# A change to a kernel

A Trainium2 kernel in Tile for eight cores. Each change is traced through the code before it is run; then its result is given, and at the end why.

## The inputs

From the reference program:

~~~python
kernel_name = 'mk_xattn_ffn_d1_seqx_r8_9e0a65'
~~~

The reference program's inputs, by name, type and shape, before any split over the cores:

~~~text
x: bfloat16 [32, 56, 256]
ctx_1024: bfloat16 [32, 1500, 128]
L0_xattn_Wq: bfloat16 [256, 256]
L0_xattn_bq: bfloat16 [256]
L0_xattn_Wk: bfloat16 [128, 256]
L0_xattn_bk: bfloat16 [256]
L0_xattn_Wv: bfloat16 [128, 256]
L0_xattn_bv: bfloat16 [256]
L0_xattn_Wkv_dca: bfloat16 [128, 512]
L0_xattn_bkv_dca: bfloat16 [512]
L0_xattn_qn_w: bfloat16 [16]
L0_xattn_qn_b: bfloat16 [16]
L0_xattn_kn_w: bfloat16 [16]
L0_xattn_kn_b: bfloat16 [16]
L0_xattn_kn_dca_w: bfloat16 [16]
L0_xattn_kn_dca_b: bfloat16 [16]
L0_xattn_Wo: bfloat16 [256, 256]
L0_xattn_bo: bfloat16 [256]
L0_ffn_Wr: bfloat16 [256, 32]
L0_ffn_Wg: bfloat16 [32, 256, 176]
L0_ffn_Wu: bfloat16 [32, 256, 176]
L0_ffn_Wd: bfloat16 [32, 176, 256]
L0_ffn_Wsg: bfloat16 [256, 704]
L0_ffn_Wsu: bfloat16 [256, 704]
L0_ffn_Wsd: bfloat16 [704, 256]
L0_ffn_Wse: bfloat16 [256, 1]
~~~

## The kernel

This version passes the check below. Parts that the changes do not touch are left out, as marked.

~~~python
import numpy as np
import contextlib
import ml_dtypes
import concourse.bass as bass
from concourse import mybir
BF = mybir.dt.bfloat16
F32 = mybir.dt.float32
AF = mybir.ActivationFunctionType
ALU = mybir.AluOpType
AX = mybir.AxisListType
ALL8 = ("core_a", "core_b", "hbm")
G8 = [list(range(8))]
def input_shard_spec():
    return {
        "L0_ffn_Wg": (ALL8, None, None),
        "L0_ffn_Wu": (ALL8, None, None),
        "L0_ffn_Wd": (ALL8, None, None),
    }
def bc(ap, axis, n):
    sh = list(ap.shape)
    sh[axis] = n
    return ap.broadcast_to(sh)
def _consts():
# ... lines 24 to 28 left out
    def put(name, arr):
        nonlocal off
        m = np.zeros((128, arr.shape[1]), np.float32)
        m[: arr.shape[0]] = arr
        cols[name] = (off, arr.shape[1])
        off += arr.shape[1]
        parts.append(m)
    put("ident", np.eye(128))
    blkv = np.zeros((128, 2, 32))
    for hf in range(2):
# ... lines 39 to 47 left out
    rep = np.zeros((32, 2, 128))
    for hf in range(2):
# ... lines 50 to 59 left out
    put("iota", np.tile(np.arange(32)[None, :], (128, 1)))
# ... lines 61 to 63 left out
BOUND_SQ = 225.0
def kernel(tc, ins, outs):
    nc = tc.nc
    V, S, T, P = nc.vector, nc.scalar, nc.tensor, nc.gpsimd
    ET = mybir.EngineType
    W = {k.replace("L0_xattn_", "").replace("L0_ffn_", ""): v for k, v in ins.items()}
    out = outs[0]
    blob, cols, nfirst = _consts()
    NB = blob.shape[1]
# ... lines 73 to 75 left out
    with contextlib.ExitStack() as es:
        cp = es.enter_context(tc.tile_pool(name="cp", bufs=1))
        wp = es.enter_context(tc.tile_pool(name="wp", bufs=2))
        ps_s = es.enter_context(tc.tile_pool(name="ps_s", bufs=2, space=bass.MemoryType.PSUM))
        ps_z = es.enter_context(tc.tile_pool(name="ps_z", bufs=1, space=bass.MemoryType.PSUM))
        ps_w = es.enter_context(tc.tile_pool(name="ps_w", bufs=1, space=bass.MemoryType.PSUM))
        ps_b = es.enter_context(tc.tile_pool(name="ps_b", bufs=1, space=bass.MemoryType.PSUM))
        es.enter_context(tc.manual_schedule(engines={ET.PE, ET.Activation, ET.DVE, ET.SP, ET.Pool}))
        def wps(shape, dt=F32):
            return ps_w.tile(shape, dt, tag="w", name="w")
        def bps_(shape, dt=F32):
            return ps_b.tile(shape, dt, tag="b", name="b")
        def sps(shape, dt=F32):
            return ps_s.tile(shape, dt, tag="s", name="s")
        def mm(out_, lhsT, rhs, start, stop):
            T.matmul(out_, lhsT, rhs, start=start, stop=stop, skip_group_check=True)
        ctx = ins["ctx_1024"]
        xj = ins["x"][:, :, :].rearrange("(i a r) t c -> r a t i c", r=8, a=2)
        xt = cp.tile([128, 2, 256], BF, name="xt")
        C = cp.tile([128, NB], BF, name="C")
        Wq_t = cp.tile([128, 2, 256], BF, name="Wq_t")
        Wcat = cp.tile([128, 4, 256], BF, name="Wcat")
        Wo_t = cp.tile([128, 2, 256], BF, name="Wo_t")
        braw = cp.tile([128, 8], BF, name="braw")
        nvec = cp.tile([128, 4], BF, name="nvec")
        rows = cp.tile([1, 3, 256], BF, name="rows")
        yT = cp.tile([128, 4, 1536], BF, name="yT")
        yd = cp.tile([128, 128], BF, name="yd")
        wl = cp.tile([128, 8], BF, name="wl")
        Wr_t = cp.tile([128, 2, 33], BF, name="Wr_t")
        Wsg = cp.tile([128, 2, 704], BF, name="Wsg")
        Wsu = cp.tile([128, 2, 704], BF, name="Wsu")
        Wsd = cp.tile([88, 8, 256], BF, name="Wsd")
        Wg = cp.tile([128, 4, 2, 176], BF, name="Wg")
        Wu = cp.tile([128, 4, 2, 176], BF, name="Wu")
        Wd = cp.tile([88, 4, 2, 256], BF, name="Wd")
        def cc(name, rows_=128):
            o, n = cols[name]
            return C[0:rows_, o : o + n]
# ... lines 115 to 119 left out
        P.dma_start(out=Wcat[:, 1, :], in_=W["Wv"][:, :])
        pid_a = nc.scalar.partition_id()
        pid_s = nc.sync.partition_id()
        def load_y(j):
            src = ctx[bass.ds(pid_s + 8 * j, 1), :, :].rearrange("a t c -> (a t) c")
            nc.sync.dma_start_transpose(out=yT[:, j, 0:1408], in_=src[0:1408, :])
            nc.sync.dma_start_transpose(out=yT[:, j, 1408:1488], in_=src[1404:1484, :])
# ... lines 127 to 129 left out
        P.dma_start(out=C[:, 0:nfirst], in_=cst_d[:, 0:nfirst])
        P.dma_start(out=Wq_t[:], in_=W["Wq"][:, :].rearrange("(k p) n -> p k n", p=128))
        P.dma_start(out=rows[:, 0, :], in_=W["bq"][:].unsqueeze(0))
        for hf, nm in ((0, "bk"), (1, "bv")):
# ... lines 134 to 137 left out
        eps6 = cp.tile([128, 1], F32, name="eps6")
        V.memset(eps6[:], 1e-6)
        eps5 = cp.tile([128, 1], F32, name="eps5")
        V.memset(eps5[:], 1e-5)
        onesr = cp.tile([1, 128], BF, name="onesr")
        V.memset(onesr[:], 1.0)
        eighth = cp.tile([128, 128], F32, name="eighth")
# ... lines 145 to 147 left out
        def late_loads_1():
            load_y(1)
            nc.sync.dma_start(out=Wcat[:, 2:4, :].rearrange("p a b -> p (a b)"), in_=W["Wkv_dca"][:, :])
            for j in range(4):
                nc.sync.dma_start(out=yd[32 * j : 32 * j + 16, :], in_=ctx[bass.ds(pid_s + 8 * j, 1), 1484:1500, :].rearrange("a t c -> (a t) c"))
            nc.sync.dma_start(out=rows[:, 2, :], in_=W["bkv_dca"][0:256].unsqueeze(0))
        def late_loads_2():
            load_y(2)
            nc.sync.dma_start(out=rows[:, 1, :], in_=W["bo"][:].unsqueeze(0))
            nc.sync.dma_start(out=Wo_t[:], in_=W["Wo"][:, :].rearrange("(k p) n -> p k n", p=128))
            for hf, nm in ((0, "bk"), (1, "bv")):
                b2 = W[nm][:].rearrange("(h two d) -> two h d", two=2, d=16)
                nc.sync.dma_start(out=braw[:, 4 + hf : 5 + hf], in_=b2[1].unsqueeze(2))
            bd = W["bkv_dca"][:].rearrange("(k p) -> p k", p=128)
            nc.sync.dma_start(out=braw[:, 6:8], in_=bd[:, 2:4])
        def late_loads_3():
            load_y(3)
            nc.sync.dma_start(out=C[:, nfirst:], in_=cst_d[:, nfirst:])
            nc.sync.dma_start(out=wl[:], in_=bc(wl_d[bass.ds(pid_s, 1), :], 0, 128))
            nc.sync.dma_start(out=Wr_t[:, :, 0:32], in_=W["Wr"][:, :].rearrange("(k p) n -> p k n", p=128))
            nc.sync.dma_start(out=Wr_t[:, :, 32:33], in_=W["Wse"][:, :].rearrange("(k p) n -> p k n", p=128))
        def late_loads_4():
            for e in range(4):
                nc.sync.dma_start(out=Wg[:, e], in_=W["Wg"][e].rearrange("(k p) n -> p k n", p=128))
                nc.sync.dma_start(out=Wu[:, e], in_=W["Wu"][e].rearrange("(k p) n -> p k n", p=128))
                nc.sync.dma_start(out=Wd[:, e], in_=W["Wd"][e].rearrange("(k p) n -> p k n", p=88))
            nc.sync.dma_start(out=Wsg[:], in_=W["Wsg"][:, :].rearrange("(k p) n -> p k n", p=128))
            nc.sync.dma_start(out=Wsu[:], in_=W["Wsu"][:, :].rearrange("(k p) n -> p k n", p=128))
            nc.sync.dma_start(out=Wsd[:], in_=W["Wsd"][:, :].rearrange("(k p) n -> p k n", p=88))
        nprod = cp.tile([128, 2, 2], F32, name="nprod")
        nsq = cp.tile([128, 2, 2], F32, name="nsq")
        nmax = cp.tile([128, 1], F32, name="nmax")
        flag_i = cp.tile([1, 1], mybir.dt.int32, name="flag_i")
        qab = cp.tile([128, 2, 4], F32, name="qab")
        ffc = cp.tile([128, 1], F32, name="ffc")
        V.tensor_tensor(nprod[:], bc(nvec[:, 0:2].unsqueeze(2), 2, 2), bc(nvec[:, 2:4].unsqueeze(1), 1, 2), ALU.mult)
        V.scalar_tensor_tensor(nsq[:], nprod[:], 1.0 / BOUND_SQ, nprod[:], op0=ALU.mult, op1=ALU.mult)
        for _ in range(2):
# ... lines 186 to 193 left out
        WKm = cp.tile([128, 16, 16], BF, name="WKm")
        WVm = cp.tile([128, 16, 16], BF, name="WVm")
        wc4 = Wcat[:, 0:2, :].rearrange("p a (h two d) -> p (a h) two d", two=2, d=16)
        wmean = cp.tile([128, 16], F32, name="wmean")
        for hf in range(2):
# ... lines 199 to 203 left out
        csc = cp.tile([128, 3], F32, name="csc")
# ... lines 205 to 207 left out
        identf = cp.tile([128, 128], F32, name="identf")
        P.tensor_copy(identf[:], ident)
        Vball = cp.tile([128, 2, 12, 16, 32], BF, name="Vball")
        Vb = [Vball[:, i] for i in range(2)]
        bT = cp.tile([128, 2], F32, name="bT")
        qmask = cp.tile([128, 2, 4, 4], F32, name="qmask")
        st = cp.tile([128, 2, 6], F32, name="qst")
        mv = cp.tile([128, 2, 2], F32, name="qmv")
        rs = cp.tile([128, 2], F32, name="qrs")
        xln = cp.tile([128, 2, 256], BF, name="xln")
        xlT = cp.tile([128, 2, 2, 128], BF, name="xlT")
# ... lines 219 to 227 left out
        qn = cp.tile([128, 2, 16, 16], F32, name="qn")
        QB = [cp.tile([128, 2, 4, 4, 56], BF if m == 0 else F32, name="QB%d" % m) for m in range(2)]
        hmq = cp.tile([128, 2, 2, 16], F32, name="hmq")
        tqs = cp.tile([128, 2, 2, 2, 64], F32, name="tqs")
        def coefs():
            m4 = bc(bc(cc("m4").unsqueeze(1).unsqueeze(1), 1, 2), 2, 4)
            V.tensor_tensor(qmask[:], bc(qab[:].unsqueeze(3), 3, 4), m4, ALU.mult)
        def xl_transpose(J, alloc):
            tp = alloc([128, 2, 128], BF)
            for k in range(2):
                T.transpose(tp[:, k, :], xln[:, J, 128 * k : 128 * k + 128], ident)
            V.tensor_copy(xlT[:, J], tp[:])
        def head_ln_1(dst, src, mm_, n):
            V.reduce_sum(mm_[:, 0], src, axis=AX.X)
            V.tensor_scalar(mm_[:, 0], mm_[:, 0], 1.0 / 16, None, op0=ALU.mult)
            V.tensor_tensor(dst, src, bc(mm_[:, 0].unsqueeze(2), 2, 16), ALU.subtract)
            sq = wp.tile([128, n, 16], F32, tag="hsq", name="hsq", bufs=1)
            S.activation(sq[:], dst, AF.Square)
            return sq
        def head_ln_2(dst, mm_, sq):
            vv = mm_[:, 1]
            V.reduce_sum(vv, sq[:], axis=AX.X)
            S.activation(vv, vv, AF.Ln, bias=eps6[:], scale=1.0 / 16)
            S.activation(vv, vv, AF.Exp, scale=-0.5)
            V.tensor_tensor(dst, dst, bc(vv.unsqueeze(2), 2, 16), ALU.mult)
        def build_q(m, j0, nj, h4, eng, plain=0):
            J = j0 // 2
            src = tqs[:, J, :, j0 % 2 : j0 % 2 + nj, 0:56]
            eng.tensor_scalar(QB[m][:, :, j0 : j0 + nj, h4, :], src, qmask[:, plain, m, h4 : h4 + 1], qmask[:, plain, 2 + m, h4 : h4 + 1], op0=ALU.mult, op1=ALU.add)
        def q_path(J, alloc):
            qps = alloc([128, 16, 16])
# ... lines 259 to 262 left out
            yield
# ... lines 264 to 267 left out
            tq = alloc([128, 2, 128])
# ... lines 269 to 271 left out
            yield
        kst = {}
        def k_alloc(j):
            kst[j] = dict(
                kc=wp.tile([128, 2, 1536], BF, tag="kc", name="kc"),
                sq=wp.tile([128, 2, 1536], BF, tag="sq", name="sq", bufs=1),
                rep=wp.tile([128, 2, 1536], BF, tag="rep", name="rep", bufs=1),
                kn=wp.tile([128, 2, 1536], BF, tag="kn", name="kn"),
            )
        def k_unit(j, c, hf, evac, sqeng, alloc=wps):
            d = kst[j]
            cs = slice(512 * c, 512 * c + 512)
            kp = alloc([128, 512])
            T.matmul(kp[:], WKm[:, 8 * hf : 8 * hf + 8, :].rearrange("p a b -> p (a b)"), yT[:, j, cs], start=True, stop=True)
            kc, sq = d["kc"], d["sq"]
            if evac == "v":
                V.tensor_scalar(kc[:, hf, cs], kp[:], bT[:, hf : hf + 1], None, op0=ALU.add)
            else:
                S.activation(kc[:, hf, cs], kp[:], AF.Identity, bias=bT[:, hf : hf + 1])
            if sqeng == "p":
                P.tensor_tensor(sq[:, hf, cs], kc[:, hf, cs], kc[:, hf, cs], ALU.mult)
            elif sqeng == "v":
                V.tensor_tensor(sq[:, hf, cs], kc[:, hf, cs], kc[:, hf, cs], ALU.mult)
            else:
                S.activation(sq[:, hf, cs], kp[:], AF.Square, bias=bT[:, hf : hf + 1])
        def k_var(j, chunks, alloc=wps):
            d = kst[j]
            o_ = cols["blkv"][0]
            vp = alloc([128, 512])
            d["vp"] = vp
            for hf in range(2):
                for n_, c in enumerate(chunks):
                    mm(vp[32 * n_ : 32 * n_ + 32, :], C[:, o_ + 32 * hf : o_ + 32 * hf + 32], d["sq"][:, hf, 512 * c : 512 * c + 512], hf == 0, hf == 1)
        def k_rstd(j, chunks):
            d = kst[j]
            lnv = wp.tile([96, 512], F32, tag="lnv", name="lnv", bufs=1)
            rstd = wp.tile([96, 512], BF, tag="rstd", name="rstd")
            d["rstd"] = rstd
            r = 32 * len(chunks)
            S.activation(lnv[0:r], d["vp"][0:r], AF.Ln, bias=eps6[0:r, :])
            S.activation(rstd[0:r], lnv[0:r], AF.Exp, scale=-0.5)
        def k_rep(j, chunks):
            d = kst[j]
            for n_, c in enumerate(chunks):
                for hf in range(2):
                    src = d["rstd"][32 * n_ + 8 * hf : 32 * n_ + 8 * hf + 8, :]
                    nc.sync.dma_start(out=d["rep"][:, hf, 512 * c : 512 * c + 512], in_=bc(src.unsqueeze(1), 1, 16))
        def k_mul(j, c, hf, eng):
            d = kst[j]
            cs = slice(512 * c, 512 * c + 512)
            eng.tensor_tensor(d["kn"][:, hf, cs], d["kc"][:, hf, cs], d["rep"][:, hf, cs], ALU.mult)
        def v_unit(j, u, eng="v"):
            vb = Vb[j % 2]
            t = 2 * u
            vp = wps([128, 2, 256])
            for i in range(2):
                T.matmul(vp[:, i, :], yT[:, j, 128 * (t + i) : 128 * (t + i) + 128], WVm[:].rearrange("p a b -> p (a b)"), start=True, stop=True)
            vv = vp[:].rearrange("p u (h d) -> p u h d", d=16)
            if t < 10:
                if eng == "v":
                    V.tensor_copy(vb[:, t : t + 2, :, 0:16], vv)
                else:
                    S.activation(vb[:, t : t + 2, :, 0:16], vv, AF.Copy)
            else:
                V.tensor_copy(vb[:, t, :, 0:16], vv[:, 0])
                V.tensor_scalar(vb[:, t + 1, :, 0:16], vv[:, 1], csc[:, 1:2], None, op0=ALU.mult)
        def vinit(i, lo, hi):
            P.memset(Vb[i][:, lo:hi, :, 16:32], 1.0)
        def vinit_last(i):
            P.tensor_copy(Vb[i][:, 11, :, 16:32], bc(bc(csc[:, 1:2].unsqueeze(2), 1, 16), 2, 16))
        stile, ptile, ztile = {}, {}, {}
        def zt4(j):
            return ztile[j][:, :, 0:224].rearrange("p k (i t) -> p k i t", i=4)
        def qk(j, t):
            s = sps([128, 2, 512])
            stile[j, t] = s
            kn = kst[j]["kn"]
            for hf in range(2):
                for c in range(4):
                    for rg in range(2):
                        r = slice(64 * rg, 64 * rg + 64)
                        mm(s[32 * c : 32 * c + 32, rg, 224 * hf : 224 * hf + 224], kn[r, hf, 128 * t + 32 * c : 128 * t + 32 * c + 32], QB[0][r, hf, j].rearrange("p a b -> p (a b)"), True, True)
        def ex(j, t):
            p = wp.tile([128, 2, 448], BF, tag="p", name="p", bufs=3)
            ptile[j, t] = p
            S.activation(p[:], stile[j, t][:, :, 0:448], AF.Exp)
        def pv(j, t):
            vb, p = Vb[j % 2], ptile[j, t]
            if t == 0:
                ztile[j] = ps_z.tile([128, 2, 512], F32, tag="z", name="z")
            z = ztile[j][:, :, 0:224].rearrange("p k (i t) -> p k i t", i=4)
            for i in range(4):
                rg, hf = i // 2, i % 2
                for kh in range(2):
                    r = slice(64 * kh, 64 * kh + 64)
                    for g in range(4):
                        h_ = hf * 8 + rg * 4 + g
                        mm(z[32 * g : 32 * g + 32, kh, i, :], vb[r, t, h_, :], p[r, rg, 224 * hf + 56 * g : 224 * hf + 56 * g + 56], t == 0 and i == 0, t == 11)
        vd = cp.tile([128, 16, 32], F32, name="vd")
        kd = cp.tile([128, 16, 16], F32, name="kd")
        hmd = cp.tile([128, 2, 16], F32, name="hmd")
        ydT = cp.tile([128, 128], BF, name="ydT")
        kdT = cp.tile([128, 2, 128], F32, name="kdT")
        pd = cp.tile([128, 2, 448], F32, name="pd")
        def dca_prep():
            yp_ = bps_([128, 128], BF)
            T.transpose(yp_[:], yd[:], ident)
            V.tensor_copy(ydT[:], yp_[:])
            P.memset(vd[:, :, 16:32], 1.0)
            yield
            kv = bps_([128, 2, 256])
            mm(kv[:], ydT[:], Wcat[:, 2:4, :], True, False)
            mm(kv[:, 0, :], onesr[0:1, 0:128], rows[:, 2, :], False, True)
            yield
            V.tensor_copy(vd[:, :, 0:16], kv[:, 1, :].rearrange("p (h d) -> p h d", d=16))
            sq_ = head_ln_1(kd[:], kv[:, 0, :].rearrange("p (h d) -> p h d", d=16), hmd, 16)
            yield
            head_ln_2(kd[:], hmd, sq_)
            yield
            kt = bps_([128, 2, 128])
            for k in range(2):
                T.transpose(kt[:, k, :], kd[:, 8 * k : 8 * k + 8, :].rearrange("p a b -> p (a b)"), identf[:])
            V.tensor_copy(kdT[:], kt[:])
            yield
        def dca_qk(rg):
            sd = bps_([128, 448])
            r = slice(64 * rg, 64 * rg + 64)
            for j in range(4):
                for hf in range(2):
                    mm(sd[32 * j : 32 * j + 32, 224 * hf : 224 * hf + 224], kdT[r, hf, 32 * j : 32 * j + 32], QB[1][r, hf, j].rearrange("p a b -> p (a b)"), True, True)
            return sd
        def dca_pv(z, j):
            r = slice(32 * j, 32 * j + 16)
            for i in range(4):
                rg, hf = i // 2, i % 2
                for g in range(4):
                    mm(z[32 * g : 32 * g + 32, i, :], vd[r, hf * 8 + rg * 4 + g, :], pd[r, rg, 224 * hf + 56 * g : 224 * hf + 56 * g + 56], True, True)
        zslow = cp.tile([128, 2, 4, 4, 56], F32, name="zslow")
        zs = cp.tile([128, 2, 4, 128], F32, name="zs")
        cxd = cp.tile([128, 2, 256], F32, name="cxd")
        x1 = cp.tile([128, 2, 256], F32, name="x1")
        def slow_path():
            ones_b = cp.tile([128, 128], BF, name="ones_b")
# ... lines 415 to 427 left out
            m_ = cp.tile([128, 4, 4], F32, name="m_")
            dm = cp.tile([128, 4, 112], BF, name="dm")
            def col_max(src, nj):
                tm = bps_([112, 4, 128])
                for c in range(4):
                    T.transpose(tm[:, c, :], src[:, 112 * c : 112 * c + 112], identf[:])
                if nj == 1:
                    V.reduce_max(m_[0:112, :, 0], tm[:], axis=AX.X)
                else:
                    V.reduce_max(m_[0:112], tm[:].rearrange("p c (j k) -> p c j k", j=4)[:, :, :, 0:16], axis=AX.X)
            def diag_neg(j):
                for c in range(4):
                    V.tensor_scalar(dm[0:112, c, :], ident[0:112, 0:112], m_[0:112, c, j : j + 1], -1.0, op0=ALU.mult, op1=ALU.mult)
# ... lines 441 to 456 left out
            dm2 = cp.tile([128, 2, 4, 112], BF, name="dm2")
# ... lines 458 to 502 left out
        k_alloc(0)
        k_unit(0, 0, 0, "a", "a", wps)
        k_unit(0, 0, 1, "v", "v", sps)
        q0 = q_path(0, bps_)
        next(q0)
        k_var(0, (0,))
        next(q0)
        k_rstd(0, (0,))
        next(q0)
        k_unit(0, 1, 0, "a", "v", sps)
        o_ = cols["rep"][0]
        for hf in range(2):
            rp = sps([128, 512])
            mm(rp[:], C[0:32, o_ + 128 * hf : o_ + 128 * hf + 128], kst[0]["rstd"][0:32, :], True, True)
            V.tensor_tensor(kst[0]["kn"][:, hf, 0:512], kst[0]["kc"][:, hf, 0:512], rp[:], ALU.mult)
        next(q0)
        for h4 in range(4):
            build_q(0, 0, 1, h4, V)
# ... lines 521 to 536 left out
        xBf = cp.tile([128, 2, 256], F32, name="xBf")
        wlo = cp.tile([128, 8, 128], BF, name="wlo")
        wlf = cp.tile([128, 8], F32, name="wlf")
        def chain(*gs):
            for g in gs:
                yield from g
        def q1_steps():
            V.tensor_scalar(xln[:, 1, :], xt[:, 1, :], mv[:, 1, 0:1], rs[:, 1:2], op0=ALU.subtract, op1=ALU.mult)
            yield
            xl_transpose(1, bps_)
            yield
            yield from q_path(1, bps_)
            for h4 in range(4):
                build_q(0, 2, 2, h4, P)
            for h4 in range(4):
                build_q(1, 0, 2, h4, P)
            for h4 in range(4):
                build_q(1, 2, 2, h4, P)
            yield
        def normalise(zsrc, dst, alloc):
            zt = alloc([128, 4, 4, 32])
            for i in range(4):
                T.transpose(zt[:, i].rearrange("p a b -> p (a b)"), zsrc[:, i, :], identf[:])
            yield
            rd = wp.tile([128, 4, 4], F32, tag="rd", name="rd")
            V.reciprocal(rd[:], zt[:, :, :, 16])
            V.tensor_tensor(
                dst.rearrange("p (hf rg g d) -> p rg hf g d", hf=2, rg=2, g=4),
                zt[:, :, :, 0:16].rearrange("p (rg hf) g d -> p rg hf g d", rg=2),
                bc(rd[:].rearrange("p (rg hf) g -> p rg hf g", rg=2).unsqueeze(4), 4, 16),
                ALU.mult,
            )
        def dca_rest():
            for rg in range(2):
                sd = dca_qk(rg)
                yield
                S.activation(pd[:, rg, :], sd[:], AF.Exp)
                yield
            for J in range(2):
                for a in range(2):
                    zd = bps_([128, 4, 56])
                    dca_pv(zd, 2 * J + a)
                    yield
                    V.scalar_tensor_tensor(zs[:, 1, :, 64 * a : 64 * a + 56], zd[:], ffc[:, 0:1], zslow[:, 1, 2 * J + a], op0=ALU.mult, op1=ALU.add)
                yield from normalise(zs[:, 1], cxd[:, J, :], bps_)
                yield
        def bias_steps():
            bvf = cp.tile([128, 2], F32, name="bvf")
            V.tensor_tensor(bvf[:], braw[:, 4:6], braw[:, 6:8], ALU.add)
            bvs = cp.tile([128, 2, 2], BF, name="bvs")
            V.tensor_copy(bvs[:, 0, :], bvf[:])
            V.tensor_tensor(bvs[:, 1, :], bvf[:], bvs[:, 0, :], ALU.subtract)
            yield
            bops = bps_([128, 256])
            for i in range(2):
                for k in range(2):
                    T.matmul(bops[:], bc(bvs[:, i, k : k + 1], 1, 128), Wo_t[:, k, :], start=(k == 0 and i == 0), stop=False)
            T.matmul(bops[:], onesr[0:1, :], rows[:, 1, :], start=False, stop=True)
            yield
            V.tensor_tensor(xBf[:], bc(bops[:].unsqueeze(1), 1, 2), xt[:], ALU.add)
            yield
        def wlo_steps():
            V.tensor_copy(wlf[:], wl[:])
            for r in range(8):
                V.scalar_tensor_tensor(wlo[:, r, :], cc("same"), wlf[:, r : r + 1], cc("cross"), op0=ALU.mult, op1=ALU.add)
                if r % 2:
                    yield
        hb = cp.tile([128, 2, 288], BF, name="hb")
        hf32 = cp.tile([128, 256], F32, name="hf32")
        hTall = cp.tile([128, 2, 2, 128], BF, name="hTall")
        hlT = cp.tile([128, 2, 128], BF, name="hlT")
        sgate = cp.tile([128, 2], F32, name="sgate")
        wfull = cp.tile([128, 32], BF, name="wfull")
        ev = cp.tile([128, 8, 288], BF, name="ev")
        CT = cp.tile([128, 8, 128], BF, name="CT")
        base = cp.tile([128, 32], BF, name="base")
        xeT = cp.tile([128, 2, 128], BF, name="xeT")
        pw = cp.tile([32, 2, 128], BF, name="pw")
        flag2 = cp.tile([1, 1], mybir.dt.int32, name="flag2")
        act = cp.tile([88, 2, 8, 128], BF, name="act")
        am = cp.tile([88, 2, 128], BF, name="am")
        ye = cp.tile([128, 256], BF, name="ye")
        yall = cp.tile([128, 8, 256], BF, name="yall")
        fin = cp.tile([128, 2, 256], BF, name="fin")
        fall = cp.tile([128, 2, 8, 256], BF, name="fall")
        def take_z(j):
            a = j % 2
            dst = zs[:, 0, :, 64 * a : 64 * a + 56]
            V.scalar_tensor_tensor(dst, zt4(j)[:, 0], ffc[:, 0:1], zslow[:, 0, j], op0=ALU.mult, op1=ALU.add)
            V.scalar_tensor_tensor(dst, zt4(j)[:, 1], ffc[:, 0:1], dst, op0=ALU.mult, op1=ALU.add)
        def post(J, alloc):
            cf = wp.tile([128, 256], F32, tag="cf", name="cf", bufs=1)
            yield from normalise(zs[:, 0], cf[:], alloc)
            V.tensor_tensor(cf[:], cf[:], cxd[:, J, :], ALU.add)
            cs_ = wp.tile([128, 2, 256], BF, tag="cs", name="cs", bufs=1)
            V.tensor_copy(cs_[:, 0], cf[:])
            V.tensor_tensor(cs_[:, 1], cf[:], cs_[:, 0], ALU.subtract)
            yield
            ct = alloc([128, 4, 128], BF)
            for k in range(4):
                T.transpose(ct[:, k, :], cs_[:, k // 2, 128 * (k % 2) : 128 * (k % 2) + 128], ident)
            yield
            cT = wp.tile([128, 4, 128], BF, tag="cT", name="cT", bufs=1)
            V.tensor_copy(cT[:], ct[:])
            ap_ = alloc([128, 256])
            for k in range(4):
                T.matmul(ap_[:], cT[:, k, :], Wo_t[:, k % 2, :], start=(k == 0), stop=(k == 3))
            yield
            V.tensor_tensor(x1[:, J, :], ap_[:], xBf[:, J, :], ALU.add)
            st2 = wp.tile([128, 6], F32, tag="st2", name="st2")
            mv2 = wp.tile([128, 2], F32, tag="mv2", name="mv2")
            V.bn_stats(st2[:], x1[:, J, :])
            V.bn_aggr(mv2[:], st2[:])
            yield
            r2 = wp.tile([128, 1], F32, tag="r2", name="r2")
            S.activation(r2[:], mv2[:, 1:2], AF.Ln, bias=eps5[:])
            S.activation(r2[:], r2[:], AF.Exp, scale=-0.5)
            V.tensor_scalar(hb[:, J, 0:256], x1[:, J, :], mv2[:, 0:1], r2[:, 0:1], op0=ALU.subtract, op1=ALU.mult)
            ht = alloc([128, 2, 128], BF)
            for k in range(2):
                T.transpose(ht[:, k, :], hb[:, J, 128 * k : 128 * k + 128], ident)
            V.tensor_scalar(hf32[:], x1[:, J, :], mv2[:, 0:1], r2[:, 0:1], op0=ALU.subtract, op1=ALU.mult)
            V.tensor_copy(hTall[:, J], ht[:])
            yield
        def gate(lcol, J, scale):
            e1 = wp.tile([128, 1], F32, tag="e1", name="e1")
            V.tensor_scalar(e1[:], lcol, -80.0, None, op0=ALU.max)
            S.activation(e1[:], e1[:], AF.Exp, scale=-1.0)
            V.tensor_scalar(e1[:], e1[:], 1.0, 1.0 / scale, op0=ALU.add, op1=ALU.mult)
            V.reciprocal(sgate[:, J : J + 1], e1[:])
        def route(J, alloc):
            hl = wp.tile([128, 256], BF, tag="hl", name="hl", bufs=1)
            V.tensor_tensor(hl[:], hf32[:], hb[:, J, 0:256], ALU.subtract)
            ht = alloc([128, 2, 128], BF)
            for k in range(2):
                T.transpose(ht[:, k, :], hl[:, 128 * k : 128 * k + 128], ident)
            yield
            V.tensor_copy(hlT[:], ht[:])
# ... lines 675 to 677 left out
            for k in range(2):
                T.matmul(lp[:], hlT[:, k, :], Wr_t[:, k, :], start=False, stop=(k == 1))
            yield
            lg = wp.tile([128, 33], F32, tag="lg", name="lg")
            V.tensor_copy(lg[:], lp[:])
            m8 = wp.tile([128, 8], F32, tag="m8", name="m8")
            V.max(m8[:], lg[:, 0:32])
            V.tensor_scalar(hb[:, J, 256:288], lg[:, 0:32], m8[:, 3:4], csc[:, 2:3], op0=ALU.is_ge, op1=ALU.mult)
            with tc.collective(replica_groups=G8, shared_outs=[ev[:]], sems=1) as cl:
                (rsem,) = cl.sems
# ... lines 688 to 690 left out
            nm = wp.tile([128, 2], F32, tag="nm", name="nm")
            V.tensor_scalar(nm[:, 0:1], m8[:, 0:1], -1.0, None, op0=ALU.mult)
            e_ = wp.tile([128, 32], F32, tag="e_", name="e_")
# ... lines 694 to 696 left out
            yield
            V.tensor_tensor(e_[:], e_[:], hb[:, J, 256:288], ALU.mult)
            V.reduce_sum(nm[:, 1:2], e_[:], axis=AX.X)
            V.tensor_scalar(nm[:, 1:2], nm[:, 1:2], 0.5, None, op0=ALU.max)
# ... lines 701 to 703 left out
            yield
            mk = ev[:, :, 256:288]
            mo = wp.tile([128, 9, 4], BF, tag="mo", name="mo")
# ... lines 707 to 709 left out
            ng = wp.tile([128, 8, 4], F32, tag="ng", name="ng")
            V.tensor_scalar(ng[:], mo[:, 0:8, :], -4096.0, 4096.0, op0=ALU.mult, op1=ALU.add)
            yield
            pp = alloc([128, 8, 4])
            mm(pp[:], cc("tri"), mo[:, 0:8, :], True, False)
            for r in range(8):
                mm(pp[:, 0 : r + 1, :], cc("cross"), bc(mo[:, r : r + 1, :], 1, r + 1), False, r == 7 and J == 0)
                if r < 7:
                    mm(pp[:, r + 1 : 8, :], cc("samecross"), bc(mo[:, r : r + 1, :], 1, 7 - r), False, False)
            if J:
                mm(pp[:], cc("onesv"), bc(mo[:, 8:9, :], 1, 8), False, True)
            yield
            V.tensor_tensor(ng[:], ng[:], pp[:], ALU.add)
            sel = wp.tile([128, 32, 32], BF, tag="sel", name="sel", bufs=1)
            V.tensor_tensor(sel[:], bc(ng[:].rearrange("p a b -> p (a b)").unsqueeze(2), 2, 32), bc(cc("iota").unsqueeze(1), 1, 32), ALU.is_equal)
            yield
            pt = alloc([32, 2, 128])
            mm(pt[:, 0, :], hb[:, J, 256:288], cc("tri"), True, False)
            for r in range(8):
                mm(pt[:, 0, :], mk[:, r, :], wlo[:, r, :], False, r == 7 and J == 0)
            if J:
                mm(pt[:, 0, :], base[:], cc("onesv"), False, True)
            mm(pt[:, 1, :], wfull[:], ident, False, True)
            yield
# ... lines 734 to 741 left out
            if J == 0:
                bt = wp.tile([128, 32], F32, tag="bt", name="bt")
# ... lines 744 to 747 left out
                mn = wp.tile([1, 1], F32, tag="mn", name="mn")
# ... lines 749 to 751 left out
        def glu(dst, gp, up, silu):
            n = gp.shape[-1]
            th = wp.tile([88, 512], F32, tag="th", name="th", bufs=2)
            if silu:
                S.activation(th[:, 0:n], gp, AF.Silu)
            else:
                S.activation(th[:, 0:n], gp, AF.Tanh, scale=0.5)
                V.scalar_tensor_tensor(th[:, 0:n], th[:, 0:n], 1.0, gp, op0=ALU.add, op1=ALU.mult)
            V.tensor_tensor(dst, th[:, 0:n], up, ALU.mult)
        def cmat(alloc):
            exm = cc("expand", 32)
            for q in range(2):
                wb = alloc([128, 4, 128])
                for k in range(4):
                    mm(wb[:, k, :], exm[:, 128 * (4 * q + k) : 128 * (4 * q + k) + 128], pw[:, 1, :], True, True)
                yield
                wbs = wp.tile([128, 4, 128], F32, tag="wbs", name="wbs", bufs=1)
                S.activation(wbs[:].rearrange("p a b -> p (a b)"), wb[:].rearrange("p a b -> p (a b)"), AF.Copy)
                pb = alloc([128, 4, 128])
                for k in range(4):
                    mm(pb[:, k, :], exm[:, 128 * (4 * q + k) : 128 * (4 * q + k) + 128], pw[:, 0, :], True, True)
                yield
                V.scalar_tensor_tensor(CT[:, 4 * q : 4 * q + 4, :], pb[:], csc[:, 0:1], wbs[:], op0=ALU.is_equal, op1=ALU.mult)
                yield
        def experts(J, alloc):
            gu = alloc([88, 2, 2, 128])
            for f in range(2):
                for i, w_ in enumerate((Wg, Wu)):
                    for e in range(4):
                        for k in range(2):
                            mm(gu[:, i, f, 32 * e : 32 * e + 32], w_[:, e, k, 88 * f : 88 * f + 88], xeT[:, k, 32 * e : 32 * e + 32], k == 0 and e == 0 and i == 0 and f == 0, k == 1)
                yield
            glu(am[:].rearrange("p a b -> p (a b)"), gu[:, 0].rearrange("p a b -> p (a b)"), gu[:, 1].rearrange("p a b -> p (a b)"), False)
            yield
            yp = alloc([128, 256])
            for f in range(2):
                for e in range(4):
                    mm(yp[32 * e : 32 * e + 32, :], am[:, f, 32 * e : 32 * e + 32], Wd[:, e, f, :], f == 0, f == 1)
            V.tensor_scalar(ye[:], yp[:], 0.5, None, op0=ALU.mult)
            with tc.collective(replica_groups=G8, shared_outs=[yall[:]], sems=1) as cl:
                (rsem,) = cl.sems
                cl.remote_dma_broadcast_einops(yall[:], ye[:], remote_sem=rsem, repeat="R p f -> S p R f")
                cl.wait_inc(rsem, 16, acquire=[yall[:]])
            yield
        def combine(J, alloc):
            cpz = alloc([128, 256])
            for k in range(8):
                T.matmul(cpz[:], CT[:, k, :], yall[:, k, :], start=(k == 0), stop=(k == 7))
            yield
            V.tensor_tensor(x1[:, J, :], cpz[:], x1[:, J, :], ALU.add)
            yield
        def shared_mm(J, f0, nf, gu):
            for i, w_ in enumerate((Wsg, Wsu)):
                for f in range(nf):
                    for k in range(2):
                        mm(gu[0:88, i, 128 * f : 128 * f + 128], w_[:, k, 88 * (f0 + f) : 88 * (f0 + f) + 88], hTall[:, J, k, :], k == 0 and f == 0 and (i == 0 or nf == 4), k == 1)
        def shared_glu(J, f0, nf, gu, silu):
            glu(act[:, J, f0 : f0 + nf, :].rearrange("p a b -> p (a b)"), gu[0:88, 0, 0 : 128 * nf], gu[0:88, 1, 0 : 128 * nf], silu)
        def shared_down(J, alloc):
            sp = alloc([128, 256])
            for f in range(8):
                T.matmul(sp[:], act[:, J, f, :], Wsd[:, f, :], start=(f == 0), stop=(f == 7))
            V.scalar_tensor_tensor(fin[:, J, :], sp[:], sgate[:, J : J + 1], x1[:, J, :], op0=ALU.mult, op1=ALU.add)
        oj = out[:, :, :].rearrange("(i a r) t c -> a i t r c", r=8, a=2)
        def put_out(J):
            with tc.collective(replica_groups=G8, shared_outs=[fall[:, J]], sems=1) as cl:
                (rsem,) = cl.sems
                cl.remote_dma_broadcast_einops(fall[:, J], fin[:, J, :], remote_sem=rsem, repeat="R p f -> S p R f")
                cl.wait_inc(rsem, 16, acquire=[fall[:, J]])
            for a in range(2):
                nc.sync.dma_start(out=oj[a, J], in_=fall[64 * a : 64 * a + 56, J])
        def shared_steps(J, alloc):
            for f0 in range(0, 8, 2):
                gu = alloc([88, 2, 256])
                shared_mm(J, f0, 2, gu)
                yield
                shared_glu(J, f0, 2, gu, False)
                yield
            shared_down(J, alloc)
            yield
        sched = {}
        def at(i, f, *a):
            sched.setdefault(i, []).append((f, a))
        for u in range(6):
            c, hf = 1 + u // 2 if u < 4 else 0, u % 2
            if u < 4:
                at(u // 2, k_mul, 0, c, hf, V)
        for u in range(2, 6):
            at(2 * u - 4, v_unit, 0, u)
        at(1, vinit, 1, 0, 11)
        at(1, vinit_last, 1)
        units = [(c, hf) for c in range(3) for hf in range(2)]
        for j in range(1, 4):
            b0 = 12 * (j - 1)
            at(b0, k_alloc, j)
            for u, (c, hf) in enumerate(units):
                at(b0 + (1 if j == 1 else 0) + u, k_unit, j, c, hf, "vvavva"[u], "p")
                at(b0 + 6 + u, v_unit, j, u)
                at(b0 + 10 + u // 2 + (c > 1) , k_mul, j, c, hf, V)
            at(b0 + 7, k_var, j, (0, 1, 2))
            at(b0 + 7, k_rstd, j, (0, 1, 2))
            at(b0 + 7, k_rep, j, (0, 1, 2))
        at(0, late_loads_2)
        at(4, late_loads_3)
        at(9, late_loads_4)
        at(32, lambda: S.preload_act_table_set("exp_and_others"))
        b1 = chain(q1_steps(), dca_prep(), dca_rest(), bias_steps(), wlo_steps())
        b2 = chain(post(0, bps_), route(0, bps_), cmat(bps_), experts(0, bps_), combine(0, bps_), shared_steps(0, bps_))
        tiles = [(j, t) for j in range(4) for t in range(12)]
        for i, (j, t) in enumerate(tiles):
# ... lines 862 to 870 left out
            for _ in range(2):
                if i >= 3 and next(b1, "end") == "end" and i >= 25:
                    next(b2, None)
        pv(3, 11)
        for _ in b1:
            pass
        S.preload_act_table_set("natural_log_exp_and_others")
        take_z(3)
        c1 = post(1, wps)
        for _ in c1:
            next(b2, None)
        for _ in b2:
            pass
        put_out(0)
        lps = wps([128, 1])
        for k in range(2):
            mm(lps[:], hTall[:, 1, k, :], Wr_t[:, k, 32:33], k == 0, k == 1)
        gate(lps[:], 1, 1.0)
        more = nc.values_load(flag2[0:1, 0:1], engines=[ET.PE, ET.Activation, ET.DVE, ET.Pool], min_val=0, max_val=1)
        with tc.If(more > 0):
            for _ in chain(route(1, wps), cmat(wps), experts(1, wps), combine(1, wps)):
# ... lines 892 to 904 left out
~~~

## The check

Each version is built for the chip and then run in the instruction-level simulator with its race detector on. The run must end, and the outputs must be finite and agree with the reference within bounds. A version can fail by a data race, a semaphore race, a deadlock, NaN or inf, wrong values, a read of memory that it has not written, or a refusal by the build. The simulator fills memory that was never written with NaN and refuses most reads of bytes that still belong to an earlier tile. Tile gives a tile its slot at its first write; tiles of one tag take their slots in the order in which the code first writes them, while other ready work may be reordered; a deadlock over slots is found when the kernel is built.

## Change 1, to the kernel above

~~~diff
--- before.py
+++ after.py
@@ -260,11 +260,12 @@
             for k in range(2):
                 mm(q2, xlT[:, J, k, :], Wq_t[:, k, :], k == 0, False)
             mm(q2, onesr[0:1, :], rows[:, 0, :], False, True)
-            yield
             sq = head_ln_1(qn[:, J], qps[:], hmq[:, J], 16)
             yield
             head_ln_2(qn[:, J], hmq[:, J], sq)
             yield
+            if J:
+                yield
             tq = alloc([128, 2, 128])
             for k in range(2):
                 T.transpose(tq[:, k, :], qn[:, J, 8 * k : 8 * k + 8, :].rearrange("p a b -> p (a b)"), identf[:])
@@ -275,8 +276,6 @@
             kst[j] = dict(
                 kc=wp.tile([128, 2, 1536], BF, tag="kc", name="kc"),
                 sq=wp.tile([128, 2, 1536], BF, tag="sq", name="sq", bufs=1),
-                rep=wp.tile([128, 2, 1536], BF, tag="rep", name="rep", bufs=1),
-                kn=wp.tile([128, 2, 1536], BF, tag="kn", name="kn"),
             )
         def k_unit(j, c, hf, evac, sqeng, alloc=wps):
             d = kst[j]
@@ -312,12 +311,17 @@
             S.activation(rstd[0:r], lnv[0:r], AF.Exp, scale=-0.5)
         def k_rep(j, chunks):
             d = kst[j]
+            d["rep"] = wp.tile([128, 2, 1536], BF, tag="rep", name="rep", bufs=1)
             for n_, c in enumerate(chunks):
                 for hf in range(2):
                     src = d["rstd"][32 * n_ + 8 * hf : 32 * n_ + 8 * hf + 8, :]
                     nc.sync.dma_start(out=d["rep"][:, hf, 512 * c : 512 * c + 512], in_=bc(src.unsqueeze(1), 1, 16))
+        def kn_alloc(j):
+            kst[j]["kn"] = wp.tile([128, 2, 1536], BF, tag="kn", name="kn")
         def k_mul(j, c, hf, eng):
             d = kst[j]
+            if "kn" not in d:
+                kn_alloc(j)
             cs = slice(512 * c, 512 * c + 512)
             eng.tensor_tensor(d["kn"][:, hf, cs], d["kc"][:, hf, cs], d["rep"][:, hf, cs], ALU.mult)
         def v_unit(j, u, eng="v"):
@@ -382,11 +386,11 @@
             kv = bps_([128, 2, 256])
             mm(kv[:], ydT[:], Wcat[:, 2:4, :], True, False)
             mm(kv[:, 0, :], onesr[0:1, 0:128], rows[:, 2, :], False, True)
-            yield
             V.tensor_copy(vd[:, :, 0:16], kv[:, 1, :].rearrange("p (h d) -> p h d", d=16))
             sq_ = head_ln_1(kd[:], kv[:, 0, :].rearrange("p (h d) -> p h d", d=16), hmd, 16)
             yield
             head_ln_2(kd[:], hmd, sq_)
+            yield
             yield
             kt = bps_([128, 2, 128])
             for k in range(2):
@@ -508,9 +512,9 @@
         k_var(0, (0,))
         next(q0)
         k_rstd(0, (0,))
-        next(q0)
         k_unit(0, 1, 0, "a", "v", sps)
         o_ = cols["rep"][0]
+        kn_alloc(0)
         for hf in range(2):
             rp = sps([128, 512])
             mm(rp[:], C[0:32, o_ + 128 * hf : o_ + 128 * hf + 128], kst[0]["rstd"][0:32, :], True, True)
@@ -557,7 +561,6 @@
             zt = alloc([128, 4, 4, 32])
             for i in range(4):
                 T.transpose(zt[:, i].rearrange("p a b -> p (a b)"), zsrc[:, i, :], identf[:])
-            yield
             rd = wp.tile([128, 4, 4], F32, tag="rd", name="rd")
             V.reciprocal(rd[:], zt[:, :, :, 16])
             V.tensor_tensor(
@@ -569,16 +572,16 @@
         def dca_rest():
             for rg in range(2):
                 sd = dca_qk(rg)
-                yield
                 S.activation(pd[:, rg, :], sd[:], AF.Exp)
                 yield
             for J in range(2):
+                zd = bps_([128, 2, 4, 56])
                 for a in range(2):
-                    zd = bps_([128, 4, 56])
-                    dca_pv(zd, 2 * J + a)
-                    yield
-                    V.scalar_tensor_tensor(zs[:, 1, :, 64 * a : 64 * a + 56], zd[:], ffc[:, 0:1], zslow[:, 1, 2 * J + a], op0=ALU.mult, op1=ALU.add)
-                yield from normalise(zs[:, 1], cxd[:, J, :], bps_)
+                    dca_pv(zd[:, a], 2 * J + a)
+                for a in range(2):
+                    V.scalar_tensor_tensor(zs[:, 1, :, 64 * a : 64 * a + 56], zd[:, a], ffc[:, 0:1], zslow[:, 1, 2 * J + a], op0=ALU.mult, op1=ALU.add)
+                yield
+                normalise(zs[:, 1], cxd[:, J, :], bps_)
                 yield
         def bias_steps():
             bvf = cp.tile([128, 2], F32, name="bvf")
@@ -592,7 +595,6 @@
                 for k in range(2):
                     T.matmul(bops[:], bc(bvs[:, i, k : k + 1], 1, 128), Wo_t[:, k, :], start=(k == 0 and i == 0), stop=False)
             T.matmul(bops[:], onesr[0:1, :], rows[:, 1, :], start=False, stop=True)
-            yield
             V.tensor_tensor(xBf[:], bc(bops[:].unsqueeze(1), 1, 2), xt[:], ALU.add)
             yield
         def wlo_steps():
@@ -603,6 +605,7 @@
                     yield
         hb = cp.tile([128, 2, 288], BF, name="hb")
         hf32 = cp.tile([128, 256], F32, name="hf32")
+        hl = cp.tile([128, 256], BF, name="hl")
         hTall = cp.tile([128, 2, 2, 128], BF, name="hTall")
         hlT = cp.tile([128, 2, 128], BF, name="hlT")
         sgate = cp.tile([128, 2], F32, name="sgate")
@@ -626,22 +629,22 @@
             V.scalar_tensor_tensor(dst, zt4(j)[:, 1], ffc[:, 0:1], dst, op0=ALU.mult, op1=ALU.add)
         def post(J, alloc):
             cf = wp.tile([128, 256], F32, tag="cf", name="cf", bufs=1)
-            yield from normalise(zs[:, 0], cf[:], alloc)
+            normalise(zs[:, 0], cf[:], alloc)
             V.tensor_tensor(cf[:], cf[:], cxd[:, J, :], ALU.add)
             cs_ = wp.tile([128, 2, 256], BF, tag="cs", name="cs", bufs=1)
             V.tensor_copy(cs_[:, 0], cf[:])
             V.tensor_tensor(cs_[:, 1], cf[:], cs_[:, 0], ALU.subtract)
             yield
+            yield
             ct = alloc([128, 4, 128], BF)
             for k in range(4):
                 T.transpose(ct[:, k, :], cs_[:, k // 2, 128 * (k % 2) : 128 * (k % 2) + 128], ident)
-            yield
             cT = wp.tile([128, 4, 128], BF, tag="cT", name="cT", bufs=1)
             V.tensor_copy(cT[:], ct[:])
+            yield
             ap_ = alloc([128, 256])
             for k in range(4):
                 T.matmul(ap_[:], cT[:, k, :], Wo_t[:, k % 2, :], start=(k == 0), stop=(k == 3))
-            yield
             V.tensor_tensor(x1[:, J, :], ap_[:], xBf[:, J, :], ALU.add)
             st2 = wp.tile([128, 6], F32, tag="st2", name="st2")
             mv2 = wp.tile([128, 2], F32, tag="mv2", name="mv2")
@@ -652,11 +655,13 @@
             S.activation(r2[:], mv2[:, 1:2], AF.Ln, bias=eps5[:])
             S.activation(r2[:], r2[:], AF.Exp, scale=-0.5)
             V.tensor_scalar(hb[:, J, 0:256], x1[:, J, :], mv2[:, 0:1], r2[:, 0:1], op0=ALU.subtract, op1=ALU.mult)
+            V.tensor_scalar(hf32[:], x1[:, J, :], mv2[:, 0:1], r2[:, 0:1], op0=ALU.subtract, op1=ALU.mult)
+            yield
             ht = alloc([128, 2, 128], BF)
             for k in range(2):
                 T.transpose(ht[:, k, :], hb[:, J, 128 * k : 128 * k + 128], ident)
-            V.tensor_scalar(hf32[:], x1[:, J, :], mv2[:, 0:1], r2[:, 0:1], op0=ALU.subtract, op1=ALU.mult)
             V.tensor_copy(hTall[:, J], ht[:])
+            V.tensor_tensor(hl[:], hf32[:], hb[:, J, 0:256], ALU.subtract)
             yield
         def gate(lcol, J, scale):
             e1 = wp.tile([128, 1], F32, tag="e1", name="e1")
@@ -664,20 +669,17 @@
             S.activation(e1[:], e1[:], AF.Exp, scale=-1.0)
             V.tensor_scalar(e1[:], e1[:], 1.0, 1.0 / scale, op0=ALU.add, op1=ALU.mult)
             V.reciprocal(sgate[:, J : J + 1], e1[:])
-        def route(J, alloc):
-            hl = wp.tile([128, 256], BF, tag="hl", name="hl", bufs=1)
-            V.tensor_tensor(hl[:], hf32[:], hb[:, J, 0:256], ALU.subtract)
+        def choose(J, alloc):
             ht = alloc([128, 2, 128], BF)
             for k in range(2):
                 T.transpose(ht[:, k, :], hl[:, 128 * k : 128 * k + 128], ident)
-            yield
             V.tensor_copy(hlT[:], ht[:])
+            yield
             lp = alloc([128, 33])
             for k in range(2):
                 T.matmul(lp[:], hTall[:, J, k, :], Wr_t[:, k, :], start=(k == 0), stop=False)
             for k in range(2):
                 T.matmul(lp[:], hlT[:, k, :], Wr_t[:, k, :], start=False, stop=(k == 1))
-            yield
             lg = wp.tile([128, 33], F32, tag="lg", name="lg")
             V.tensor_copy(lg[:], lp[:])
             m8 = wp.tile([128, 8], F32, tag="m8", name="m8")
@@ -701,7 +703,7 @@
             V.reciprocal(nm[:, 1:2], nm[:, 1:2])
             V.tensor_scalar(wfull[:], e_[:], nm[:, 1:2], None, op0=ALU.mult)
             yield
-            yield
+        def route(J, alloc):
             mk = ev[:, :, 256:288]
             mo = wp.tile([128, 9, 4], BF, tag="mo", name="mo")
             V.tensor_copy(mo[:, 0:8, :], ev[:, :, bass.ds(pid_v * 4 + 256, 4)])
@@ -718,7 +720,6 @@
                     mm(pp[:, r + 1 : 8, :], cc("samecross"), bc(mo[:, r : r + 1, :], 1, 7 - r), False, False)
             if J:
                 mm(pp[:], cc("onesv"), bc(mo[:, 8:9, :], 1, 8), False, True)
-            yield
             V.tensor_tensor(ng[:], ng[:], pp[:], ALU.add)
             sel = wp.tile([128, 32, 32], BF, tag="sel", name="sel", bufs=1)
             V.tensor_tensor(sel[:], bc(ng[:].rearrange("p a b -> p (a b)").unsqueeze(2), 2, 32), bc(cc("iota").unsqueeze(1), 1, 32), ALU.is_equal)
@@ -730,7 +731,6 @@
             if J:
                 mm(pt[:, 0, :], base[:], cc("onesv"), False, True)
             mm(pt[:, 1, :], wfull[:], ident, False, True)
-            yield
             V.tensor_copy(pw[:], pt[:])
             yield
             for k in range(2):
@@ -764,13 +764,12 @@
                 wb = alloc([128, 4, 128])
                 for k in range(4):
                     mm(wb[:, k, :], exm[:, 128 * (4 * q + k) : 128 * (4 * q + k) + 128], pw[:, 1, :], True, True)
-                yield
                 wbs = wp.tile([128, 4, 128], F32, tag="wbs", name="wbs", bufs=1)
                 S.activation(wbs[:].rearrange("p a b -> p (a b)"), wb[:].rearrange("p a b -> p (a b)"), AF.Copy)
+                yield
                 pb = alloc([128, 4, 128])
                 for k in range(4):
                     mm(pb[:, k, :], exm[:, 128 * (4 * q + k) : 128 * (4 * q + k) + 128], pw[:, 0, :], True, True)
-                yield
                 V.scalar_tensor_tensor(CT[:, 4 * q : 4 * q + 4, :], pb[:], csc[:, 0:1], wbs[:], op0=ALU.is_equal, op1=ALU.mult)
                 yield
         def experts(J, alloc):
@@ -780,7 +779,6 @@
                     for e in range(4):
                         for k in range(2):
                             mm(gu[:, i, f, 32 * e : 32 * e + 32], w_[:, e, k, 88 * f : 88 * f + 88], xeT[:, k, 32 * e : 32 * e + 32], k == 0 and e == 0 and i == 0 and f == 0, k == 1)
-                yield
             glu(am[:].rearrange("p a b -> p (a b)"), gu[:, 0].rearrange("p a b -> p (a b)"), gu[:, 1].rearrange("p a b -> p (a b)"), False)
             yield
             yp = alloc([128, 256])
@@ -797,7 +795,6 @@
             cpz = alloc([128, 256])
             for k in range(8):
                 T.matmul(cpz[:], CT[:, k, :], yall[:, k, :], start=(k == 0), stop=(k == 7))
-            yield
             V.tensor_tensor(x1[:, J, :], cpz[:], x1[:, J, :], ALU.add)
             yield
         def shared_mm(J, f0, nf, gu):
@@ -824,39 +821,38 @@
             for f0 in range(0, 8, 2):
                 gu = alloc([88, 2, 256])
                 shared_mm(J, f0, 2, gu)
-                yield
                 shared_glu(J, f0, 2, gu, False)
                 yield
-            shared_down(J, alloc)
-            yield
         sched = {}
         def at(i, f, *a):
             sched.setdefault(i, []).append((f, a))
-        for u in range(6):
-            c, hf = 1 + u // 2 if u < 4 else 0, u % 2
-            if u < 4:
-                at(u // 2, k_mul, 0, c, hf, V)
-        for u in range(2, 6):
-            at(2 * u - 4, v_unit, 0, u)
+        for u in range(4):
+            at(1 + u // 2, k_mul, 0, 1 + u // 2, u % 2, V)
+        for u, i in ((2, 0), (3, 3), (4, 6), (5, 8)):
+            at(i, v_unit, 0, u)
         at(1, vinit, 1, 0, 11)
         at(1, vinit_last, 1)
         units = [(c, hf) for c in range(3) for hf in range(2)]
         for j in range(1, 4):
             b0 = 12 * (j - 1)
-            at(b0, k_alloc, j)
+            at(0 if j == 1 else b0 - 6, k_alloc, j)
             for u, (c, hf) in enumerate(units):
-                at(b0 + (1 if j == 1 else 0) + u, k_unit, j, c, hf, "vvavva"[u], "p")
-                at(b0 + 6 + u, v_unit, j, u)
-                at(b0 + 10 + u // 2 + (c > 1) , k_mul, j, c, hf, V)
-            at(b0 + 7, k_var, j, (0, 1, 2))
-            at(b0 + 7, k_rstd, j, (0, 1, 2))
-            at(b0 + 7, k_rep, j, (0, 1, 2))
+                at(u if j == 1 else b0 - 6 + 2 * u, k_unit, j, c, hf, "vvavva"[u], "p" if j > 1 else "pvpvpv"[u])
+                at(b0 + 9 + 2 * u, v_unit, j, u)
+                at(b0 + 10 + c, k_mul, j, c, hf, P if (c, hf) in ((1, 1), (2, 1)) else V)
+            b1_ = b0 + 6
+            at(b1_, k_var, j, (0, 1, 2))
+            at(b1_ + 1, k_rstd, j, (0, 1, 2))
+            at(b1_ + 1, k_rep, j, (0, 1, 2))
         at(0, late_loads_2)
         at(4, late_loads_3)
         at(9, late_loads_4)
         at(32, lambda: S.preload_act_table_set("exp_and_others"))
-        b1 = chain(q1_steps(), dca_prep(), dca_rest(), bias_steps(), wlo_steps())
-        b2 = chain(post(0, bps_), route(0, bps_), cmat(bps_), experts(0, bps_), combine(0, bps_), shared_steps(0, bps_))
+        def idle(n):
+            for _ in range(n):
+                yield
+        b1 = chain(q1_steps(), dca_prep(), bias_steps(), wlo_steps(), dca_rest())
+        b2 = chain(post(0, bps_), choose(0, bps_), shared_steps(0, bps_), route(0, bps_), cmat(bps_), experts(0, bps_), idle(3), combine(0, bps_))
         tiles = [(j, t) for j in range(4) for t in range(12)]
         for i, (j, t) in enumerate(tiles):
             ex(j, t)
@@ -868,9 +864,8 @@
                     take_z(tiles[i - 1][0])
             for f, a in sched.get(i, []):
                 f(*a)
-            for _ in range(2):
-                if i >= 3 and next(b1, "end") == "end" and i >= 25:
-                    next(b2, None)
+            if i >= 2 and next(b1, "end") == "end" and i >= 26:
+                next(b2, None)
         pv(3, 11)
         for _ in b1:
             pass
@@ -881,6 +876,7 @@
             next(b2, None)
         for _ in b2:
             pass
+        shared_down(0, bps_)
         put_out(0)
         lps = wps([128, 1])
         for k in range(2):
@@ -888,7 +884,7 @@
         gate(lps[:], 1, 1.0)
         more = nc.values_load(flag2[0:1, 0:1], engines=[ET.PE, ET.Activation, ET.DVE, ET.Pool], min_val=0, max_val=1)
         with tc.If(more > 0):
-            for _ in chain(route(1, wps), cmat(wps), experts(1, wps), combine(1, wps)):
+            for _ in chain(choose(1, wps), route(1, wps), cmat(wps), experts(1, wps), combine(1, wps)):
                 pass
             S.preload_act_table_set("silu_and_others")
         S.preload_act_table_set("silu_and_others")
~~~

### Trace

1. Hunks in diff order.
   - `q_path`: one yield goes, and J=1 gets an empty yield before `tq`.
   - `rep` is now created in `k_rep`, `kn` in `kn_alloc`/`k_mul`.
   - `dca_prep`: yields move.
   - Prologue: one `next(q0)` is dropped and `kn_alloc(0)` added.
   - `normalise` becomes a plain function.
   - `dca_rest`: one `zd` of [128, 2, 4, 56] replaces two of [128, 4, 56], tag "b".
   - `bias_steps` loses a yield.
   - `hl` moves from wp to cp and is written in `post`.
   - `post`, `cmat`, `experts` and `combine` move or lose yields.
   - `route` splits into `choose` and `route`; `shared_down` moves after b2.
   - The schedule gets new trip numbers, some `k_mul` on Pool, and one generator step per trip.

2. Does the count of `next(q0)` still match? `q_path(0)` now yields after `head_ln_1`, after `head_ln_2`, and at the end: three. The prologue calls `next(q0)` before `k_var`, after it, and before `build_q`: three. The last call reaches the end of the `tq` part, so `tqs` is filled before `build_q(0, 0, 1, h4, V)` reads it.

3. Is `kn` or `rep` used under its key before it exists? `kn_alloc(0)` precedes the first prologue write. For j=1 the first `k_mul` is at trip 10, with c=1 at 11 and c=2 at 12. Old c=0 was also at trip 10 after the tile work, so the unseen `qk` must run one tile ahead: `qk(1,0)` at trip 11, `qk(1,4)` at 15, `qk(1,8)` at 19. All follow their chunks. `k_rep(1)` at 7 precedes trip 10. For j=0 the call of `k_rep` is left out; `k_mul(0, ...)` at trips 1 and 2 rests on it.

4. Do the slots turn over?
   - `kc` (2): kc(2) is written at 6, and kc(0) is last read at 2; kc(3) at 18, kc(1) last read at 12.
   - `rep` (1): rep(2) at 19 after rep(1) at 12; rep(3) at 31 after 24.
   - `kn` (2): kn(2) at 22 after `qk(0,11)` at 10; kn(3) at 34 after `qk(1,11)` at 22.
   - `sq` (1): at trip 6 `k_var(1)` is appended in the j=1 loop, before `k_unit(2,0)` of the j=2 loop, so sq(1) is read first.

5. Tag "w" has one slot. `k_var(1)` at trip 6 writes `vp`, and `k_rstd(1)` reads it at 7. Between them `k_unit(2, 0, 0)` at trip 6 takes the slot, so its matmul waits for an ACT instruction issued later. Can that close a cycle? PE and then DVE (evacuation "v") stop. ACT must pass the generator step of trip 6 and `ex(7)`. `qk` of tile 7 was issued in trip 6 ahead of the schedule list. The b1 steps run: 2 xln, 3 transpose, 4 `head_ln_1`, 5 `head_ln_2`, 6 the empty `if J: yield`. No ACT work stands there, so Ln at trip 7 runs and frees the slot. No cycle.

6. The same at 18/19: `k_unit(3, 0, 0)` waits for `k_rstd(2)` at 19. The b1 steps go on: 7 tq, 8 build_q, 9 to 13 `dca_prep` (12 empty), 14 and 15 bias, 16 to 19 `wlo_steps`. Trip 18 is DVE work only. `v_unit(1,5)` at 19 precedes `k_rstd(2)` but copies on DVE. At 31 `v_unit(2,5)` precedes `k_rstd(3)`; PE has finished the step of trip 30, and `ex(31)` needs only `qk` of trip 30. These waits end.

7. V operands: `v_unit(1,u)` at 9+2u writes t=2u, and `pv(1,2u)` is at 13+2u. For j=0, u=5 is at 8 and `pv(0,10)` at 11. Vb[0] is rewritten from 21, after `pv(0,11)` at 12. Vb[1] is rewritten from 33, after `pv(1,11)` at 24. Loads of yT[:, 2] (trip 0) and yT[:, 3] (trip 4) precede trips 6 and 18.

8. `dca_rest` takes trips 20 and 21 for the two rg. Trips 22 and 24 hold the merged `zd`. Its size is 2·4·56·4 = 1792 bytes, so both halves lie in one 2 KiB bank. For J=0, `dca_pv(zd[:, 0], 0)` uses `r = slice(32 * j, 32 * j + 16)`, partitions 0 to 15. `dca_pv(zd[:, 1], 1)` uses partitions 32 to 47. For J=1 they are 64 to 79 and 96 to 111. Each writes `z[32 * g : 32 * g + 32, i, :]` for g 0 to 3, so all four quadrants are written by both.

9. Is anything between the two row tiles? The second group of 16 matmuls follows the first on PE with no intervening reader; the two `V.scalar_tensor_tensor` now come after both. Formerly each `a` took its own `zd` in the one-slot tag, so the second waited for DVE to read the first. The last matmul of a=0 (g=3, quadrant 3) and the first of a=1 (g=0) differ in column tile, but later a=1 matmuls reach quadrant 3 only three issues later. The Trainium skill's PSUM page says different row tiles cannot access the same bank at the same time, that software must synchronise them, and that the hardware raises PSUM_COLLISION. Its TensorE page says matmuls in distinct row groups run concurrently, with starts about 4 ns apart. In-order completion does not separate those accesses. Tile gives same-tile PE writes queue order only, which does not cover row tiles.

10. Does other printed code do this? `qk` puts rg in separate banks through `s[..., rg, ...]` with 512 floats each. `pv` puts kh in separate banks, and `take_z` adds the two. `dca_qk` keeps one rg per `sd`. The merged `zd` is the one place where disjoint row tiles share a bank without a wait. `start=True` on each is harmless by itself, since nothing there accumulates.

11. Later parts. b1 ends at trip 26 and b2 starts: `post(0)` 26 to 31, `choose(0)` 32 to 35, `shared_steps` 36 to 39, then `route`. `hl` and `hf32` of J=0 are consumed by 32, before `post(1)` after the loop rewrites them. `zs[:, 0]` is complete from `take_z(1)` at 24 and is read at 26; `take_z(2)` is at 36. `shared_down(0, bps_)` follows combine and all of `act[:, 0]`. Parts of `choose` and `route` are left out; no printed line of `route` names a local of `choose`.

12. Pool `k_mul` has SBUF bf16 operands only, which is legal.

13. Weighing: slots, step counts and names hold. The one fault is at trips 22 and 24, two row tiles writing one bank and the same quadrants with only queue order. A checker that models it reports a PSUM conflict; one that does not would see correct numbers. The forecast is a bank conflict reported as a race.

Verdict before the run: it fails with a data race (chance of passing: 36 in 100).

### Result

The version failed with a data race.

~~~text
concourse.bass_interp.WorkerRaceCondition: Worker process crashed during simulation: 1 (exit code 1), 2 (exit code 1), 3 (exit code 1), 4 (exit code 1), 5 (exit code 1), 6 (exit code 1), 7 (exit code 1), 8 (exit code 1)
Worker 1 raised bass_rust.PsumBankConflict: PSUM bank conflict (core 0): PE WRITE(b_6239) and the earlier PE WRITE(b_6239) both use PSUM bank 7, partitions 0-31, and nothing orders them: the earlier instruction is PE instruction #2384 and engine PE is only synchronized with PE instructions through #2273. PSUM collision: two Tensor Engine matmuls from different row tiles (stationary operands at SBUF partitions 0 and 32, tiling mode 32x32) write the same PSUM bank quadrant (partitions 0-31 and 0-31) without ordering. The PE array runs different row tiles of one tiling mode concurrently; on trn2  [cut]
Prior Instruction I-6252 :  PE Matmult out=[dt.float32@b_6239_set+168:[[448, 32], [1, 56]]] in=[dt.float32@pd_224_set+672:[[896, 16], [1, 56]], dt.float32@vd_219_set+384:[[512, 16], [1, 32]]] start_tensor_calc=True stop_tensor_calc=True tile_size=(32, 32) tile_position=(0, 0)  layer=timed_kernel
Current Instruction I-6256 :  PE Matmult out=[dt.float32@b_6239_set+224:[[448, 32], [1, 56]]] in=[dt.float32@pd_224_set+28672:[[896, 16], [1, 56]], dt.float32@vd_219_set+16384:[[512, 16], [1, 32]]] start_tensor_calc=True stop_tensor_calc=True tile_size=(32, 32) tile_position=(32, 0)  layer=timed_kernel
Prior Instruction Traceback:
File "kernel.py", line 867, in kernel
if i >= 2 and next(b1, "end") == "end" and i >= 26:
File "kernel.py", line 546, in chain
yield from g
File "kernel.py", line 580, in dca_rest
dca_pv(zd[:, a], 2 * J + a)
File "kernel.py", line 412, in dca_pv
mm(z[32 * g : 32 * g + 32, i, 
~~~

## Trying a fix

Steps 8 and 9 found this fault. I-6252 and I-6256, at `tile_position` (0, 0) and (32, 0), write `b_6239` in bank 7, partitions 0-31, unordered. A repair needs a DVE read between the two row tiles; the one-slot tag "b" gives it.

~~~diff
--- before.py
+++ after.py
@@ -576,9 +576,8 @@
                 yield
             for J in range(2):
-                zd = bps_([128, 2, 4, 56])
                 for a in range(2):
-                    dca_pv(zd[:, a], 2 * J + a)
-                for a in range(2):
-                    V.scalar_tensor_tensor(zs[:, 1, :, 64 * a : 64 * a + 56], zd[:, a], ffc[:, 0:1], zslow[:, 1, 2 * J + a], op0=ALU.mult, op1=ALU.add)
+                    zd = bps_([128, 4, 56])
+                    dca_pv(zd, 2 * J + a)
+                    V.scalar_tensor_tensor(zs[:, 1, :, 64 * a : 64 * a + 56], zd[:], ffc[:, 0:1], zslow[:, 1, 2 * J + a], op0=ALU.mult, op1=ALU.add)
                 yield
                 normalise(zs[:, 1], cxd[:, J, :], bps_)
~~~

The second `zd` takes the slot only after DVE has read the first, and that read waits for the first 16 matmuls, so the row tiles are ordered. Each read is issued before the next write, so the slot closes no cycle. The yields stay as they are, and the trips with them. The risk left is a second fault after trip 22 that the stop hid; steps 4 to 7 and 11 find none in the printed lines. Chance of passing: 88 in 100.

The patched version passed the check.

The pass confirms that ordering the two row tiles removes the conflict and that nothing later fails the check; the patched version was not run on a chip. The patch cures the fault and keeps the yields, giving up only the merged `zd` and its back-to-back matmul groups. "A repair needs a DVE read" is too narrow: the rule asks for any real wait or an explicit drain between the two row tiles, or a separate bank for each. The printed pools already fill all eight banks, so here the second bank would have to come from another tag. Step 10 finds no other such place in the printed lines; the left-out ones that the run executed rest on the pass alone.

## Why change 1 failed

The Trainium skill's PSUM page gives the rule: different row tiles may not access one bank at the same time, and software must synchronise them. Before the change, each `a` took its own `zd` from the one-slot tag "b", so DVE had read the first group before PE wrote the second.

The hazard is real on trn2: the page measured error 1004 at four or more fp32 columns per matmul, and here there are 56. This kernel on a chip was not run.

The trace in hindsight. The forecast was right. Step 9 decided it: it saw that only queue order separates the `a=0` and `a=1` matmuls and that the old one-slot `zd` had made the second group wait for DVE. Step 8 supplied the size, the row partitions and the shared quadrants. The message shows the pair for J=0: stationary operands at partitions 0 and 32, one bank, partitions 0-31, and no order between the two writes.

Step 3's tile lead of `qk`, and the trips given to `qk` and `pv` in steps 4 to 7, rest on left-out lines of the trip loop. So was step 2's claim that `tqs` is filled, and part of step 11.

The result settles the doubt in step 13 over whether the checker models row tiles. The patched version passes with the rest of the change in place, so the slot and schedule doubts of steps 3 to 7 met no fault in the simulator. It keeps the yields of `dca_rest`, so the trips traced in steps 8 and 11 are unchanged by it.

To carry over. When a change merges PSUM tiles so that successive matmuls share a bank, compare the start partitions of their SBUF operands. Different row tiles of one tiling mode writing the same quadrants of one bank need a real wait or an explicit drain between them, or a bank each, because PE queue order is not enough.
